# A change to a kernel

A Trainium2 kernel in raw Bass. Each change is traced through the code before it is run; then its result is given, and at the end why.

## The inputs

From the reference program:

~~~python
kernel_name = 'mk_xattn_ffn_d4_seqx_r4_756ab0'
~~~

The reference program's inputs, by name, type and shape:

~~~text
x: float32 [16, 256, 256]
ctx_2048: float32 [16, 256, 512]
itok_Bx1_68_817: int32 [16, 1]
mask_BxS2_if0: int32 [16, 256]
mask_BxS2_ik0: int32 [16, 256]
mask_BxS2_fk1: float32 [16, 256]
L0_xattn_b: float32 [256]
L0_ffn_router_w: float32 [256, 8]
L0_ffn_w1: float32 [8, 256, 1024]
L0_ffn_w2: float32 [8, 1024, 256]
L0_ffn_bias: float32 [1, 1, 256]
L1_xattn_W_in: float32 [256, 256]
L1_xattn_b_in: float32 [256]
L1_xattn_g_res: float32 [256]
L1_xattn_g_init: float32 [512]
L1_ffn_gate_w: float32 [8, 256]
L1_ffn_w_gate: float32 [8, 256, 352]
L1_ffn_w_up: float32 [8, 256, 352]
L1_ffn_w_down: float32 [8, 352, 256]
L1_ffn_sw_gate: float32 [256, 352]
L1_ffn_sw_up: float32 [256, 352]
L1_ffn_sw_down: float32 [352, 256]
L1_ffn_shared_gate_w: float32 [1, 256]
L2_xattn_b: float32 [1]
L2_ffn_n1_w: float32 [256]
L2_ffn_n2_w: float32 [256]
L2_ffn_wq: float32 [256, 256]
L2_ffn_wk: float32 [256, 256]
L2_ffn_wv: float32 [256, 256]
L2_ffn_wo: float32 [256, 256]
L2_ffn_qn_w: float32 [16]
L2_ffn_kn_w: float32 [16]
L2_ffn_gate_w: float32 [4, 256]
L2_ffn_e0_up: float32 [512, 256]
L2_ffn_e0_down: float32 [256, 512]
L2_ffn_e1_w1: float32 [512, 256]
L2_ffn_e1_w2: float32 [512, 256]
L2_ffn_e1_down: float32 [256, 512]
L2_ffn_e2_l1: float32 [512, 256]
L2_ffn_e2_l2: float32 [512, 512]
L2_ffn_e2_l3: float32 [512, 512]
L2_ffn_e2_l4: float32 [256, 512]
L2_ffn_e3_down: float32 [256, 256]
L2_ffn_e3_up: float32 [512, 256]
L2_ffn_e3_out: float32 [256, 512]
L3_xattn_W_src: float32 [512, 512]
L3_xattn_b_src: float32 [512]
L3_xattn_W_tgt: float32 [256, 256]
L3_xattn_b_tgt: float32 [256]
L3_xattn_W_out: float32 [256, 512]
L3_xattn_b_out: float32 [256]
L3_ffn_weight: float32 [256, 256]
L3_ffn_bias: float32 [256]
~~~

## The kernel

This version passes the check below. Parts that the changes do not touch are left out, as marked.

~~~python
from contextlib import ExitStack
import numpy as np
import concourse.bass as bass
from concourse import mybir
P = 128
F32 = mybir.dt.float32
BF16 = mybir.dt.bfloat16
I32 = mybir.dt.int32
U32 = mybir.dt.uint32
ALU = mybir.AluOpType
ACT = mybir.ActivationFunctionType
AX = mybir.AxisListType
F16 = mybir.dt.float16
B, S, D = 16, 256, 256
# ... lines 15 to 32 left out
NEG = -2.0 ** 100
# ... lines 34 to 48 left out
    def sb(self, name, shape, dt=F32):
        return self.stack.enter_context(self.nc.sbuf_tensor(f"{self.name}_{name}", shape, dt))
    def ps(self, name, shape=(P, 512), dt=F32):
        return self.stack.enter_context(self.nc.psum_tensor(f"{self.name}_{name}", list(shape), dt))
    def sem(self, name):
        s = self.nc.alloc_semaphore(name=f"{self.name}_{name}")
        self.sems.append(s)
        return s
def bc(ap, n):
    return ap.unsqueeze(2).to_broadcast([ap.shape[0], ap.shape[1], n])
class Norm:
    NQ = 4
    GQ = NT // NQ
    def __init__(self, nc, g, src, out, kind="ln", scale=1.0, rms_out=None, gain=None, turned=None,
                 live=None):
        self.live = live
        self.nc, self.g, self.src, self.out, self.kind, self.scale = nc, g, src, out, kind, scale
# ... lines 66 to 84 left out
    def statistics(self, dve, q):
        nc, ts = self.nc, range(q * self.GQ, (q + 1) * self.GQ)
        for t in ts:
            nc.vector.bn_stats(self.stats[:, t, :], self.src[:, t, :]).then_inc(self.stats_done, 1)
# ... lines 89 to 92 left out
        g = slice(q * self.GQ, (q + 1) * self.GQ)
# ... lines 94 to 101 left out
    def second(self, dve, q):
        if self.double:
            nc, g = self.nc, slice(q * self.GQ, (q + 1) * self.GQ)
# ... lines 105 to 109 left out
    def apply(self, dve, q):
        nc, g = self.nc, slice(q * self.GQ, (q + 1) * self.GQ)
# ... lines 112 to 123 left out
        for t in range(q * self.GQ, (q + 1) * self.GQ):
            if self.kind == "rms":
                m = nc.vector.scalar_tensor_tensor(self.out[:, t, :], self.src[:, t, :], first[:, t:t + 1],
                                                   self.gain_sb[:, :], ALU.mult, ALU.mult)
            else:
                m = nc.vector.tensor_scalar(self.out[:, t, :], self.src[:, t, :], self.mv[:, t, 0:1],
                                            first[:, t:t + 1], ALU.subtract, ALU.mult)
            if self.rms_out is not None:
                m = nc.vector.tensor_scalar(self.rms_out[:, t, :], self.src[:, t, :], self.mv[:, t, 0:1],
# ... lines 133 to 142 left out
    def on_vector(self, dve, before=lambda dve, q: None):
# ... lines 144 to 157 left out
    def root(self, pool, which, q):
        if which == 0 or self.double:
            g = slice(q * self.GQ, (q + 1) * self.GQ)
# ... lines 161 to 164 left out
    def on_pool(self, pool, before=lambda pool, q: None):
# ... lines 166 to 176 left out
        self.root(pool, 1, 3)
    def on_sync(self, sp):
        if self.gain is not None:
            sp.dma_start(self.gain_sb[:, :], self.gain.to_broadcast([P, D])).then_inc(self.gain_in, 16)
    def on_tensor(self, pe):
        v = self.out if self.rms_out is None else self.rms_out
        for n in range(NT // TB if self.turned else 0):
            pe.wait_ge(self.normed, (n + 1) * TB)
            if n >= 4:
                pe.wait_ge(self.t_lo, n - 3)
            for u in range(TB):
                for k in range(KD):
                    m = pe.transpose(self.ps[n % 4][:, k, u, :], v[:, n * TB + u, k * P:k * P + P],
                                     self.g.ident[:, :])
            m.then_inc(self.t_turned, 1)
    def on_scalar(self, act):
        for n in range(NT // TB if self.turned else 0):
            act.wait_ge(self.t_turned, n + 1)
            self.nc.scalar.activation(self.turned[0][:, :, n * S:(n + 1) * S],
                                      self.ps[n % 4][:, :, :, :].rearrange("p k u q -> p k (u q)"), ACT.Copy
                                      ).then_inc(self.t_hi, 1)
def norm_stage(nc, name, norm):
    with Stage(nc, name) as st:
        norm.place(st)
        with nc.Block() as block:
            @block.sync
            def _(sp):
                norm.on_sync(sp)
            @block.vector
            def _(dve):
                norm.on_vector(dve)
            @block.gpsimd
            def _(pool):
                norm.on_pool(pool)
            @block.tensor
            def _(pe):
                norm.on_tensor(pe)
            @block.scalar
            def _(act):
                norm.on_scalar(act)
def attention_stage(nc, g, name, heads, kv, q_res, out_res, keys=None, causal=False, clears=()):
    dh = D // heads
    rows = 1024 // heads
    per = P // rows
    aux = 3 * dh
    vw = 2 * dh
    G = P // vw
    HALF = heads // 2
    NH = 2 * B
    N = B * heads
    LAG = heads + 1
    RING, VR, NPF = 6, 5, 3 * G
    BACK_AT, MAX_AT, TURN_AT = (1, 2, 6) if heads == 16 else (1, 1, 3)
    COPY_AT, DIV_AT = (4, 3) if heads == 16 else (2, 3)
    SUM_AT, SUM_OF = (6, 3) if heads == 16 else (0, 4)
    key_to = [P, S] if causal else [S, S]
    s_at = [0, key_to[0]]
    query_from = [0, P] if causal else [0, 0]
    t_at = [0, S]
    used = sum(key_to)
    bias = None if keys is None else g.bias[keys]
    with Stage(nc, name) as st:
        kvb = st.sb("kv", [P, 2, TB, 2 * D])
        qs = [st.sb(f"qs{i}", [P, TB, heads, rows], F16) for i in range(2)]
        ks = [st.sb(f"ks{i}", [P, TB, heads, rows], F16) for i in range(2)]
        va = [st.sb(f"va{r}", [P, TB, heads, vw]) for r in range(VR)]
        qT = [st.sb(f"qT{i}", [P, 4, S], F16) for i in range(RING)]
        kT = [st.sb(f"kT{i}", [P, 4, S], F16) for i in range(RING)]
        mx = [st.sb(f"mx{i}", [P, TB, HALF]) for i in range(2)]
        nm = [st.sb(f"nm{i}", [P, TB, HALF]) for i in range(2)]
        nmT = [st.sb(f"nmT{i}", [HALF, S], F16) for i in range(2)]
        oT = [st.sb(f"oT{i}", [P, 2, S]) for i in range(2)]
        pf = [st.sb(f"pf{i}", [P, TB * S]) for i in range(NPF)]
        rs = st.sb("rs", [P, 2 * TB, G])
        on = [st.sb(f"on{i}", [P, TB, P]) for i in range(2)]
        ident_h = st.sb("ident_h", [P, P], F16)
        S_ps = [st.ps(f"S{i}") for i in range(2)]
        ST_ps = [st.ps(f"ST{i}") for i in range(2)]
        O_ps = [st.ps(f"O{i}", [P, 2, S]) for i in range(2)]
        MH_ps = [st.ps(f"M{i}", [P, 8, P], F16) for i in range(2)]
# ... lines 257 to 265 stand in the diff
        chunks, q_turned, k_turned = st.sem("chunks"), st.sem("q_turned"), st.sem("k_turned")
        scored, maxed = st.sem("scored"), st.sem("maxed")
        nm_set, nm_turned, nm_rows = st.sem("nm_set"), st.sem("nm_turned"), st.sem("nm_rows")
        nm_in = [st.sem(f"nm_in{i}") for i in range(2)]
        scoredT, probs, weighed = st.sem("scoredT"), st.sem("probs"), st.sem("weighed")
        summed, o_back, o_recip = st.sem("summed"), st.sem("o_back"), st.sem("o_recip")
        o_mul, o_done = st.sem("o_mul"), st.sem("o_done")
        if clears:
            per_step = [c.shape[0] // B // P for c in clears]
# ... lines 275 to 281 stand in the diff
                    yield j, i, j * HALF + i
        with nc.Block() as block:
            @block.sync
            def _(sp):
                for j, i, n in slots():
                    b = (j + 6) // 2
                    if i == 0 and j % 2 == 0 and 0 <= b < B:
                        if b >= 2:
                            sp.wait_ge(v_set, b - 1)
                        sp.dma_start(kvb[:, b % 2, :, :], kv[b, :, :].rearrange("(t p) d -> p t d", p=P)
                                     ).then_inc(kv_in[b % 2], 16)
                    b = j // 2
                    if clears and i == 0 and j % 2 == 0 and 0 <= b < B:
                        if b == 0:
                            sp.wait_ge(zeros_set, 1)
                        for c, m, done in zip(clears, per_step, cleared):
                            sp.dma_start(c[b * m * P:(b + 1) * m * P, :].rearrange("(p r) d -> p r d", p=P),
                                         zeros[:, 0:m, :]).then_inc(done, 16)
                    h = j - 1
                    if i == COPY_AT and 0 <= h < NH:
                        sp.wait_ge(nm_rows, h + 1)
                        for a in range(per):
                            row = a * rows + aux + 2
                            sp.dma_start(qT[h % RING][row:row + 1, 0:HALF // per, :], nmT[h % 2][a:HALF:per, :]
                                         ).then_inc(nm_in[h % 2], 16)
                for i in range(len(clears)):
                    sp.wait_ge(cleared[i], 16 * B)
            @block.gpsimd
            def _(pool):
                for s in (*qs, *ks):
                    nc.gpsimd.memset(s[:, :, :, :], 0.0).then_inc(consts, 1)
                nc.gpsimd.tensor_copy(ident_h[:, :], g.ident[:, :]).then_inc(consts, 1)
                pool.wait_ge(consts, 5)
                for s in ks:
                    nc.gpsimd.memset(s[:, :, :, aux + 2:aux + 3], -1.0).then_inc(consts, 1)
                if bias:
# ... lines 318 to 330 stand in the diff
                    q = q_res[:, b * TB:(b + 1) * TB, :].rearrange("p t (h d) -> p t h d", d=dh)
                    k = kvb[:, b % 2, :, 0:D].rearrange("p t (h d) -> p t h d", d=dh)
                    v = kvb[:, b % 2, :, D:2 * D].rearrange("p t (h d) -> p t h d", d=dh)
                    sq, sk = qs[b % 2], ks[b % 2]
                    pool.wait_ge(kv_in[b % 2], (b // 2 + 1) * 16)
                    if b >= 2:
                        pool.wait_ge(chunks, 4 * (b - 1))
                    nc.gpsimd.tensor_copy(sq[:, :, :, 0:dh], q).then_inc(k_hi, 1)
                    nc.gpsimd.tensor_copy(sk[:, :, :, 0:dh], k).then_inc(k_hi, 1)
                    if bias:
                        for r in range(2):
                            nc.gpsimd.tensor_copy(
                                sk[:, :, :, aux + r],
                                bias[r][:, b * TB:(b + 1) * TB].unsqueeze(2).to_broadcast([P, TB, heads]))
                    pool.wait_ge(k_hi, 2 * b + 2)
                    nc.gpsimd.tensor_copy(sq[:, :, :, dh:2 * dh], sq[:, :, :, 0:dh])
                    nc.gpsimd.tensor_copy(sk[:, :, :, 2 * dh:3 * dh], sk[:, :, :, 0:dh])
                    nc.gpsimd.tensor_tensor(out=sq[:, :, :, 2 * dh:3 * dh], in0=q, in1=sq[:, :, :, 0:dh],
                                            op=ALU.subtract)
                    nc.gpsimd.tensor_tensor(out=sk[:, :, :, dh:2 * dh], in0=k, in1=sk[:, :, :, 0:dh],
                                            op=ALU.subtract).then_inc(stacked, 1)
                    if b < VR:
                        pool.wait_ge(v_ones, b + 1)
                    else:
                        pool.wait_ge(weighed, 4 * (b - VR + 1))
                    nc.gpsimd.tensor_copy(va[b % VR][:, :, :, 0:dh], v).then_inc(v_set, 1)
                def add(h):
                    b = h // 2
                    x = g.x[:, b * TB:(b + 1) * TB, h % 2 * P:h % 2 * P + P]
                    pool.wait_ge(o_mul, h + 1)
                    nc.gpsimd.tensor_tensor(out=x, in0=x, in1=on[h % 2][:, :, :], op=ALU.add).then_inc(o_done, 1)
                for j, i, n in slots():
                    b = (j + 4) // 2
                    if i == 0 and j % 2 == 0 and 0 <= b < B:
                        stack(b)
                    if i == HALF - 1 and out_res is None and 0 <= j - 4 < NH:
                        add(j - 4)
# ... lines 368 to 373 stand in the diff
                    if u == 0:
                        if n % HALF == 0:
                            pe.wait_ge(q_turned, h + 1)
                            pe.wait_ge(k_turned, h + 1)
                        if n >= 2:
                            pe.wait_ge(maxed, n - 1)
                    m = pe.matmul(S_ps[n % 2][:, s_at[u]:s_at[u] + key_to[u]],
# ... lines 381 to 388 stand in the diff
                    h = n // HALF
                    j, r0 = n % HALF // per, n % per * rows
                    if u == 0:
                        if n % HALF == 0:
                            pe.wait_ge(nm_in[h % 2], (h // 2 + 1) * 16 * per)
                        if n >= 2:
                            pe.wait_ge(probs, n - 1)
                    m = pe.matmul(ST_ps[n % 2][:, t_at[u]:t_at[u] + S - query_from[u]],
# ... lines 397 to 404 stand in the diff
                    h, b = w // 2, w // 4
                    if c == 0:
                        pe.wait_ge(probs, (w + 1) * G)
                        if w % 4 == 0:
                            pe.wait_ge(v_set, b + 1)
                        if w % 2 == 0 and h >= 2:
                            pe.wait_ge(summed, h - 1)
                    for lane in range(G):
                        n = w * G + lane
                        m = pe.matmul(O_ps[h % 2][lane * vw:(lane + 1) * vw, w % 2, query_from[c]:S],
                                      va[b % VR][:, c, n % heads, :],
                                      pf[n % NPF][:, t_at[c]:t_at[c] + S - query_from[c]],
                                      start=(c == 0), stop=(c == TB - 1))
                    if c == TB - 1:
                        m.then_inc(weighed, 1)
                def turn(h):
                    b = h // 2
                    pe.wait_ge(stacked, b + 1)
                    if h >= 3:
                        pe.wait_ge(nm_rows, h - 2)
                    if h >= 6:
                        pe.wait_ge(o_mul, h - 5)
                    if h:
                        pe.wait_ge(q_turned, h)
                        pe.wait_ge(k_turned, h)
                    for i, s in enumerate((qs[b % 2], ks[b % 2])):
                        s = s[:, :, :, :].rearrange("p t h r -> p t (h r)")
                        for c in range(4):
                            for u in range(TB):
                                j = h % 2 * 4 + c
                                m = pe.transpose(MH_ps[i][:, c * TB + u, :], s[:, u, j * P:j * P + P], ident_h[:, :])
                        m.then_inc(chunks, 1)
                def turn_max(h):
                    pe.wait_ge(nm_set, h + 1)
                    pe.wait_ge(q_turned, min(h + 3, NH))
                    for u in range(TB):
                        m = pe.transpose(M_ps[0][0:HALF, u, :], nm[h % 2][:, u, :], g.ident[:, :])
                    m.then_inc(nm_turned, 1)
                def turn_back(h):
                    pe.wait_ge(summed, h + 1)
                    pe.wait_ge(k_turned, min(h + 6, NH))
                    if h:
                        pe.wait_ge(o_mul, h)
                    for s in range(2):
                        for u in range(TB):
                            m = pe.transpose(M_ps[1][:, s * TB + u, :], oT[h % 2][:, s, u * P:u * P + P],
                                             g.ident[:, :])
                    m.then_inc(o_back, 1)
                for j, i, n in slots():
                    for u in range(TB):
                        if 0 <= n < N:
                            score(n, u)
                        if 0 <= n - LAG < N:
                            scoreT(n - LAG, u)
                    for c in range(TB):
                        w = n - LAG - G - 1 - c * G // 2
                        if w % G == 0 and 0 <= w < N:
                            weigh(w // G, c)
                    if i == BACK_AT and 0 <= j - 4 < NH:
                        turn_back(j - 4)
                    if i == MAX_AT and 0 <= j - 1 < NH:
                        turn_max(j - 1)
                    if i == TURN_AT and 0 <= j + 2 < NH:
# ... lines 468 to 473 stand in the diff
                                         MH_ps[1][:, :, :].rearrange("p (c u) q -> p c (u q)", c=4), ACT.Copy
                                         ).then_inc(k_turned, 1)
                def copy_sums(h):
                    act.wait_ge(weighed, 2 * h + 2)
                    if h >= 2:
                        act.wait_ge(o_back, h - 1)
                    nc.scalar.activation(oT[h % 2][:, :, :], O_ps[h % 2][:, :, :], ACT.Copy).then_inc(summed, 1)
                def exps(n):
                    act.wait_ge(scoredT, n + 1)
                    if n >= NPF:
                        act.wait_ge(weighed, (n - NPF) // G + 1)
                    nc.scalar.activation(pf[n % NPF][:, 0:used], ST_ps[n % 2][:, 0:used], ACT.Exp).then_inc(probs, 1)
                for j, i, n in slots():
                    if i == 0 and 0 <= j + 1 < NH:
                        copy_keys(j + 1)
                    if i == SUM_AT and 0 <= j - SUM_OF < NH:
                        copy_sums(j - SUM_OF)
                    if 0 <= n - LAG < N:
                        exps(n - LAG)
            @block.vector
            def _(dve):
                for v in va:
                    nc.vector.memset(v[:, :, :, :], 1.0).then_inc(v_ones, 1)
                if clears:
                    nc.vector.memset(zeros[:, :, :], 0.0).then_inc(zeros_set, 1)
                def copy_queries(h):
                    dve.wait_ge(chunks, 2 * h + 1)
                    if h >= RING:
                        dve.wait_ge(scoredT, (h - RING + 1) * HALF)
                    nc.vector.tensor_copy(qT[h % RING][:, :, :],
                                          MH_ps[0][:, :, :].rearrange("p (c u) q -> p c (u q)", c=4)
                                          ).then_inc(q_turned, 1)
                def maxima(n):
                    h, i = n // HALF, n % HALF
                    dve.wait_ge(scored, n + 1)
                    if i == 0 and h >= 2:
                        dve.wait_ge(nm_set, h - 1)
                    ps = S_ps[n % 2]
                    if causal:
                        for u in range(TB):
                            m = nc.vector.tensor_reduce(mx[h % 2][:, u, i:i + 1], ps[:, s_at[u]:s_at[u] + key_to[u]],
                                                        AX.X, ALU.max)
                    else:
                        m = nc.vector.tensor_reduce(mx[h % 2][:, :, i], ps[:, :].rearrange("p (u k) -> p u k", u=TB),
                                                    AX.X, ALU.max)
                    m.then_inc(maxed, 1)
                def bound(h):
                    dve.wait_ge(maxed, (h + 1) * HALF)
                    if h >= 2:
                        dve.wait_ge(nm_turned, h - 1)
                    nc.vector.tensor_scalar(nm[h % 2][:, :, :], mx[h % 2][:, :, :], -NEG_H, NEG_H, ALU.min, ALU.max
                                            ).then_inc(nm_set, 1)
                def copy_max(h):
                    dve.wait_ge(nm_turned, h + 1)
                    if h >= 2:
                        dve.wait_ge(nm_in[h % 2], h // 2 * 16 * per)
                    nc.vector.tensor_copy(nmT[h % 2][:, :], M_ps[0][0:HALF, 0:TB, :].rearrange("p u q -> p (u q)")
                                          ).then_inc(nm_rows, 1)
                def divide(h):
                    b = h // 2
                    sums = M_ps[1][:, :, :].rearrange("p s (g e) -> p s g e", e=vw)
                    dve.wait_ge(o_back, h + 1)
                    if h:
                        dve.wait_ge(o_mul, h)
                    nc.vector.reciprocal(rs[:, :, :], sums[:, :, :, dh]).then_inc(o_recip, 1)
                    dve.wait_ge(o_recip, h + 1)
                    if out_res is None and h >= 2:
                        dve.wait_ge(o_done, h - 1)
                    for u in range(TB):
                        if out_res is None:
                            dst = on[h % 2][:, u, :]
                        else:
                            dst = out_res[:, b * TB + u, h % 2 * P:h % 2 * P + P]
                        m = nc.vector.tensor_tensor(
                            dst.rearrange("p (s g d) -> p s g d", s=2, d=dh), sums[:, u:2 * TB:TB, :, 0:dh],
                            rs[:, u:2 * TB:TB, :].unsqueeze(3).to_broadcast([P, 2, G, dh]), ALU.mult)
                    m.then_inc(o_mul, 1)
                for j, i, n in slots():
                    if i == 0 and 0 <= j - 1 < NH:
                        bound(j - 1)
# ... lines 554 to 561 left out
def load_stage(nc, g, io):
    with Stage(nc, "load") as st:
# ... lines 564 to 573 left out
        with nc.Block() as block:
# ... lines 575 to 593 left out
            def _(pool):
                nc.gpsimd.iota(pos_i[:, :], pattern=[[P, TB]], base=0, channel_multiplier=1).then_inc(iota_done, 1)
                nc.gpsimd.memset(g.ident[:, :], 0.0).then_inc(zeroed, 1)
                nc.gpsimd.memset(g.mhalf[:, :], -0.5).then_inc(zeroed, 1)
                pool.wait_ge(zeroed, 2)
                nc.gpsimd.affine_select(out=g.ident[:, :], in_=g.ident[:, :], compare_op=ALU.not_equal, fill=1.0,
# ... lines 600 to 605 left out
            def _(dve):
# ... lines 607 to 621 left out
                then(nc.vector.tensor_scalar(total[1][:, :], total[1][:, :], -1.0, -NEG, ALU.add, ALU.mult))
                then(nc.vector.tensor_scalar(total[1][:, :], total[1][:, :], b2[:, 0:1], None, ALU.add))
                then(nc.vector.tensor_scalar(total[2][:, :], g.mask[:, :], 0.0, NEG, ALU.is_equal, ALU.mult))
# ... lines 625 to 629 left out
                for i in range(3):
                    hi, lo = g.bias[i]
# ... lines 632 to 636 left out
def turn_stage(nc, g, name, src, hi, lo):
    with Stage(nc, name) as st:
        ps = [st.ps(f"ps{i}", [P, KD, TB, P]) for i in range(4)]
        turned, hi_done, lo_done = st.sem("turned"), st.sem("hi_done"), st.sem("lo_done")
        with nc.Block() as block:
            @block.tensor
            def _(pe):
                for n in range(NT // TB):
                    if n >= 4:
                        pe.wait_ge(lo_done, n - 3)
                    for u in range(TB):
                        for k in range(KD):
                            m = pe.transpose(ps[n % 4][:, k, u, :], src[:, n * TB + u, k * P:k * P + P],
                                             g.ident[:, :])
                    m.then_inc(turned, 1)
            @block.scalar
            def _(act):
                for n in range(NT // TB):
                    act.wait_ge(turned, n + 1)
                    nc.scalar.activation(hi[:, :, n * S:(n + 1) * S],
                                         ps[n % 4][:, :, :, :].rearrange("p k u q -> p k (u q)"), ACT.Copy
# ... lines 658 to 665 left out
def route_stage(nc, g, name, hi, lo, router, experts, c, kind, shared=None, bias=None, to=None):
    E = experts
    n_cols = E + (1 if shared is not None else 0)
    with Stage(nc, name) as st:
# ... lines 670 to 681 left out
        bias_sb = st.sb("bias", [P, D])
        kept, slot = st.sb("kept", [P, NT]), st.sb("slot", [P, NT])
        total, held, base = st.sb("total", [P, E]), st.sb("held", [P, E]), st.sb("base", [P, E])
# ... lines 685 to 688 left out
        R = [st.ps(f"R{i}", [P, NT, E]) for i in range(2)]
        T = [st.ps(f"T{i}", [P, NT, E]) for i in range(2)]
        loaded, consts, step = st.sem("loaded"), st.sem("consts"), st.sem("step")
        w_split, logits, exp_in, exps = st.sem("w_split"), st.sem("logits"), st.sem("exp_in"), st.sem("exps")
        oh_done, ranks, biased = st.sem("oh_done"), st.sem("ranks"), st.sem("biased")
        with nc.Block() as block:
            @block.sync
            def _(sp):
                with nc.allow_non_contiguous_dma(reason="a router's few columns"):
# ... lines 698 to 701 left out
                    if bias is not None:
                        sp.dma_start(bias_sb[:, :], bias.to_broadcast([P, D])).then_inc(loaded, 16)
            @block.gpsimd
            def _(pool):
                nc.gpsimd.iota(order_i[:, :], pattern=[[-1, E]], base=E, channel_multiplier=0).then_inc(consts, 1)
                nc.gpsimd.memset(ones_b[:, :], 1.0).then_inc(consts, 1)
                nc.gpsimd.memset(zero[:, :], 1.0).then_inc(consts, 1)
                nc.gpsimd.iota(block_i[:, :], pattern=[[1, BLOCKS]], base=0, channel_multiplier=0
                               ).then_inc(consts, 1)
                nc.gpsimd.iota(lane_i[:, :], pattern=[[1, 1]], base=0, channel_multiplier=1).then_inc(consts, 1)
                pool.wait_ge(consts, 5)
                nc.gpsimd.affine_select(out=before_b[:, :], in_=ones_b[:, :], compare_op=ALU.is_gt, fill=0.0,
                                        base=0, pattern=[[1, P]], channel_multiplier=-1).then_inc(consts, 1)
                nc.gpsimd.tensor_copy(order[:, :], order_i[:, :]).then_inc(consts, 1)
                nc.gpsimd.tensor_copy(block_no[:, :], block_i[:, :]).then_inc(consts, 1)
                nc.gpsimd.tensor_copy(lane[:, :], lane_i[:, :]).then_inc(consts, 1)
                if bias is not None:
# ... lines 719 to 723 left out
            def _(pe):
# ... lines 725 to 733 left out
                if to is not None:
                    pe.wait_ge(consts, 9)
# ... lines 736 to 747 left out
            def _(dve):
# ... lines 749 to 755 left out
                dve.wait_ge(loaded, 16 * (1 + (shared is not None) + (bias is not None)))
# ... lines 757 to 771 left out
                dve.wait_ge(consts, 9)
# ... lines 773 to 859 left out
                if bias is not None:
# ... lines 861 to 878 left out
def experts_stage(nc, g, name, hi, lo, c, experts, looped, rows_out=None, packed=None, send=None):
# ... lines 880 to 882 left out
    R = 2 if gated_any else 4
# ... lines 884 to 890 left out
    with Stage(nc, name) as st:
# ... lines 892 to 920 left out
        base = []
# ... lines 922 to 957 left out
        with nc.Block() as block:
            @block.sync
            def _(sp):
# ... lines 961 to 970 left out
                def load(n, par, ex):
# ... lines 972 to 975 left out
                    for m, ((a, b), (at, wd)) in enumerate(zip(ex.mats, places(ex))):
                        src = ex.loads[m](n)
                        full = a // P
                        w_in = first_in[m] if first(n) else later_in
                        if full:
                            sp.dma_start(wf[:, at:at + full * b].rearrange("p (k f) -> p k f", f=b),
                                         src[0:full * P, :].rearrange("(k p) f -> p k f", p=P)
                                         ).then_inc(w_in, 16)
                        if a % P:
                            sp.dma_start(wf[0:a % P, at + full * b:at + (full + 1) * b], src[full * P:a, :]
# ... lines 986 to 997 left out
            def _(pool):
# ... lines 999 to 1008 left out
                def expert(n, par, ex):
# ... lines 1010 to 1016 left out
                    for lo_c, hi_c, rows in regions(ex):
                        m = nc.gpsimd.tensor_scalar(wf[0:rows, lo_c:hi_c], wf[0:rows, lo_c:hi_c], WS, None, ALU.mult)
# ... lines 1019 to 1021 left out
                    for lo_c, hi_c, rows in regions(ex):
                        m = nc.gpsimd.tensor_copy(wh[par][0:rows, lo_c:hi_c], wf[0:rows, lo_c:hi_c])
# ... lines 1024 to 1026 left out
                    for lo_c, hi_c, rows in regions(ex):
                        m = nc.gpsimd.tensor_tensor(out=wl[par][0:rows, lo_c:hi_c], in0=wf[0:rows, lo_c:hi_c],
                                                    in1=wh[par][0:rows, lo_c:hi_c], op=ALU.subtract)
                    m.then_inc(w_step, 1)
                def regions(ex):
                    out = []
                    for (a, b), (at, _) in zip(ex.mats, places(ex)):
# ... lines 1034 to 1114 left out
            def first_regions():
                ex = experts[0][0]
                out = []
                for (a, b), (at, _) in zip(ex.mats, places(ex)):
# ... lines 1119 to 1125 left out
            def _(act):
                if packed is None:
                    for m, (count, regions) in enumerate(first_regions()):
                        act.wait_ge(first_in[m], count)
                        for c0, c1, rows in regions:
                            done = nc.scalar.activation(wh[0][0:rows, c0:c1], wf[0:rows, c0:c1], ACT.Copy, scale=WS)
# ... lines 1132 to 1154 left out
            def _(dve):
                if packed is None:
                    for m, (count, regions) in enumerate(first_regions()):
                        dve.wait_ge(first_in[m], count)
                        dve.wait_ge(w_first_hi, m + 1)
                        for c0, c1, rows in regions:
                            done = nc.vector.scalar_tensor_tensor(wl[0][0:rows, c0:c1], wf[0:rows, c0:c1], WS,
                                                                  wh[0][0:rows, c0:c1], ALU.mult, ALU.subtract)
# ... lines 1163 to 1215 left out
def linear_stage(nc, g, name, parts, spans, post, n_steps, extra=None, cols=None, stored=None):
# ... lines 1217 to 1219 left out
    with Stage(nc, name) as st:
# ... lines 1221 to 1238 left out
        with nc.Block() as block:
            @block.sync
            def _(sp):
                at = 0
                with nc.allow_non_contiguous_dma(reason="a few small vectors, turned once"):
                    for _, _, w, gain in parts:
                        n = w[0].shape[0] // P
                        c = 0
                        for v in w:
                            src = v if cols is None else v[:, cols[0]:cols[1]]
                            sp.dma_start(wf[:, at:at + n, c:c + src.shape[1]],
                                         src.rearrange("(k p) f -> p k f", p=P)).then_inc(loaded, 16)
                            c += src.shape[1]
# ... lines 1252 to 1267 left out
            def _(act):
# ... lines 1269 to 1272 left out
                nc.scalar.activation(wh[:, :, :], wf[:, :, :], ACT.Copy, scale=WS).then_inc(w_hi, 1)
# ... lines 1274 to 1320 left out
def row_vector(src, n, width):
    def extra(st):
        v = st.sb("vector", [P, width])
        return v, 1, lambda sp, loaded: sp.dma_start(
            v[:, 0:n], src.rearrange("(o a) -> o a", o=1).to_broadcast([P, n])).then_inc(loaded, 16)
    return extra
def turn_context_stage(nc, g, name, ctx, hi, lo):
    KC = DC // P
    with Stage(nc, name) as st:
# ... lines 1330 to 1333 left out
        with nc.Block() as block:
# ... lines 1335 to 1342 left out
            def _(pe):
                for t in range(NT):
# ... lines 1345 to 1348 left out
                    for k in range(KC):
                        m = pe.transpose(ps[t % 4][:, k, :], cb[t // TB % 4][:, t % TB, k * P:k * P + P],
                                         g.ident[:, :])
                    m.then_inc(turned, 1)
            @block.scalar
            def _(act):
                for t in range(NT):
                    act.wait_ge(turned, t + 1)
                    nc.scalar.activation(hi[:, :, t * P:t * P + P], ps[t % 4][:, :, :], ACT.Copy).then_inc(hi_done, 1)
# ... lines 1358 to 1363 left out
def depool_stage(nc, g, io):
    a_step = float(-np.expm1(-POOL_EPS))
    b_coef = float(np.exp(-POOL_EPS))
    with Stage(nc, "pool") as st:
# ... lines 1368 to 1389 left out
        loaded, consts, step0, turned = st.sem("loaded"), st.sem("consts"), st.sem("step0"), st.sem("turned")
# ... lines 1391 to 1397 left out
        with nc.Block() as block:
# ... lines 1399 to 1409 left out
            def _(pool):
                nc.gpsimd.iota(row_i[:, :], pattern=[[1, S]], base=0, channel_multiplier=0).then_inc(consts, 1)
                nc.gpsimd.iota(pos_i[:, :], pattern=[[P, TB]], base=0, channel_multiplier=1).then_inc(consts, 1)
                nc.gpsimd.memset(a_row[:, :], a_step).then_inc(consts, 1)
                nc.gpsimd.memset(one_row[:, :], 1.0).then_inc(consts, 1)
                nc.gpsimd.memset(ones_b[:, :], 1.0).then_inc(consts, 1)
                nc.gpsimd.memset(eye2[:, :, :], 0.0).then_inc(consts, 1)
                pool.wait_ge(consts, 6)
                nc.gpsimd.tensor_copy(row[:, :], row_i[:, :]).then_inc(consts, 1)
                nc.gpsimd.tensor_copy(pos[:, :], pos_i[:, :]).then_inc(consts, 1)
                nc.gpsimd.affine_select(out=eye2[:, :, :], in_=eye2[:, :, :], compare_op=ALU.not_equal, fill=1.0,
                                        base=0, pattern=[[P, TB], [-1, S]], channel_multiplier=1).then_inc(consts, 1)
# ... lines 1422 to 1426 left out
            def _(pe):
                pe.wait_ge(step0, 5)
                for k in range(TB):
                    m = pe.transpose(T[:, k, :], ends[:, k * P:k * P + P], g.ident[0:B, 0:B])
# ... lines 1431 to 1465 left out
            def _(act):
                for b in range(B):
# ... lines 1468 to 1470 left out
                    nc.scalar.activation(state[b % 2][:, :, :], U[b % 2][:, :, :], ACT.Copy).then_inc(copied, 1)
            @block.vector
            def _(dve):
# ... lines 1474 to 1478 left out
                dve.wait_ge(consts, 9)
# ... lines 1480 to 1621 left out
def fp8_stage(nc, g, io, xn, out):
    GQ = 8
    with Stage(nc, "fp8") as st:
        wf, wq = st.sb("wf", [P, KD, D]), st.sb("wq", [P, KD, D], BF16)
        bias = st.sb("bias", [P, D])
# ... lines 1627 to 1635 left out
        ident_b = st.sb("ident_b", [P, P], BF16)
# ... lines 1637 to 1643 left out
        with nc.Block() as block:
            @block.sync
            def _(sp):
                sp.dma_start(wf[:, :, :], io["L3_ffn_weight"].rearrange("(k p) f -> p k f", p=P)).then_inc(loaded, 16)
                sp.dma_start(bias[:, :], io["L3_ffn_bias"].rearrange("(o d) -> o d", o=1).to_broadcast([P, D])
# ... lines 1649 to 1655 left out
            def _(pool):
                nc.gpsimd.tensor_copy(ident_b[:, :], g.ident[:, :]).then_inc(ident_set, 1)
# ... lines 1658 to 1661 left out
                for t in range(0, NT, GQ):
                    nc.gpsimd.tensor_tensor(out=g.x[:, t:t + GQ, :], in0=g.x[:, t:t + GQ, :],
                                            in1=bias[:, :].unsqueeze(1).to_broadcast([P, GQ, D]), op=ALU.add
                                            ).then_inc(biased, 1)
            @block.vector
            def _(dve):
# ... lines 1668 to 1693 left out
                def rounds(dst, src, sc, v, e):
                    then(nc.vector.tensor_scalar(v, src, sc, None, ALU.mult))
# ... lines 1696 to 1718 left out
            def _(pe):
                pe.wait_ge(ident_set, 1)
                pe.wait_ge(w_rounded, 1)
                for t in range(NT + 1):
                    if t < NT:
# ... lines 1724 to 1726 left out
                        for k in range(KD):
                            m = pe.transpose(T[t % 2][:, k, :], xq[t // GQ % 2][:, t % GQ, k * P:k * P + P],
                                             ident_b[:, :])
# ... lines 1730 to 1740 left out
            def _(act):
                for t in range(NT):
# ... lines 1743 to 1745 left out
                    nc.scalar.activation(xqT[t % 2][:, :, :], T[t % 2][:, :, :], ACT.Copy).then_inc(copied, 1)
# ... lines 1747 to 1753 left out
class Send:
    GQ = 4
    def __init__(self, xn, to, rows):
        self.xn, self.to, self.rows = xn, to, rows
# ... lines 1758 to 1760 left out
    def hi_parts(self, nc, act):
        for t in range(0, NT, self.GQ):
            nc.scalar.activation(self.parts[:, t:t + self.GQ, 0:D], self.xn[:, t:t + self.GQ, :], ACT.Copy
# ... lines 1764 to 1769 left out
    def send(self, nc, pool):
        for t in range(NT):
            if t % self.GQ == 0:
                pool.wait_ge(self.s_lo, t // self.GQ + 1)
            for i in range(2):
                nc.gpsimd.indirect_dma_start(
                    self.rows[:, :], bass.IndirectOffsetOnAxis(ap=self.to.write_row[i][:, t:t + 1], axis=0),
                    self.parts[:, t, :], None, bounds_check=self.rows.shape[0] - 1, oob_is_err=False
                ).then_inc(self.sent, 16)
        pool.wait_ge(self.sent, 2 * NT * 16)
def dispatch_stage(nc, name, send, pack):
    with Stage(nc, name) as st:
        send.place(st)
        pack.place(st)
        with nc.Block() as block:
# ... lines 1785 to 1796 left out
            def _(pool):
                pack.fill(nc)
                send.send(nc, pool)
def turn_rows_stage(nc, g, name, rows, n_rows, hi, lo):
    LT = 4
    n_loads = n_rows // (LT * P)
    with Stage(nc, name) as st:
# ... lines 1804 to 1808 left out
        with nc.Block() as block:
            @block.sync
            def _(sp):
                for n in range(n_loads):
                    if n >= 4:
                        sp.wait_ge(turned, n - 3)
                    sp.dma_start(rb[n % 4][:, :, :],
                                 rows[n * LT * P:(n + 1) * LT * P, :].rearrange("(t p) d -> p t d", p=P)
                                 ).then_inc(rows_in[n % 4], 16)
            @block.gpsimd
            def _(pool):
                nc.gpsimd.tensor_copy(ident_h[:, :], g.ident[:, :]).then_inc(ident_set, 1)
# ... lines 1821 to 1835 left out
            def _(act):
                for n in range(n_loads):
                    act.wait_ge(turned, n + 1)
                    nc.scalar.activation(hi[:, :, n * LT * P:(n + 1) * LT * P],
                                         ps[n % 4][0][:, :, :, :].rearrange("p k u q -> p k (u q)"), ACT.Copy
# ... lines 1841 to 1848 left out
def combine_stage(nc, g, name, to, rows, norm):
    NB = 8
    with Stage(nc, name) as st:
# ... lines 1852 to 1855 left out
        with nc.Block() as block:
# ... lines 1857 to 1860 left out
            def _(pool):
                def gather(pool, q):
                    for n in range(q * 2 * norm.GQ, (q + 1) * 2 * norm.GQ):
                        if n >= NB:
                            pool.wait_ge(added, n - NB + 1)
                        nc.gpsimd.indirect_dma_start(
                            yb[n % NB][:, :], None, rows[:, :],
# ... lines 1868 to 1889 left out
class Pack:
# ... lines 1891 to 1903 left out
    def fill(self, nc):
        for v in self.wf:
            nc.gpsimd.memset(v[:, :], 0.0).then_inc(self.zeroed, 1)
    def move(self, sp):
# ... lines 1908 to 1911 left out
        for e in range(self.experts):
# ... lines 1913 to 1915 left out
            for (a, b), at, load in zip(self.mats, self.places, self.loads):
                src, full = load(e), a // P
                sp.dma_start(wf[:, at:at + full * b].rearrange("p (k f) -> p k f", f=b),
                             src[0:full * P, :].rearrange("(k p) f -> p k f", p=P)).then_inc(w_in, 16)
                if a % P:
                    sp.dma_start(wf[0:a % P, at + full * b:at + (full + 1) * b], src[full * P:a, :]
# ... lines 1922 to 1927 left out
    def hi_parts(self, nc, act):
        for e in range(self.experts):
# ... lines 1930 to 1932 left out
            nc.scalar.activation(self.wp[e % 2][:, 0:self.cols], self.wf[e % 2][:, :], ACT.Copy, scale=WS
# ... lines 1934 to 1951 left out
def capacity_layer(nc, g, io):
    n_rows, rows = g.rows0.shape[0], g.rows0
    results = nc.dram_tensor("results0", (n_rows, D), F32).ap()
    to = g.to[0]
    with Stage(nc, "l0q") as tmp:
        xn = tmp.sb("xn", [P, NT, D])
        with Stage(nc, "l0h") as turned:
            hi, lo = turned.sb("hi", [P, KD, NT * P], F16), turned.sb("lo", [P, KD, NT * P], F16)
            norm_stage(nc, "l0gn", Norm(nc, g, g.x, xn, turned=(hi, lo)))
            route_stage(nc, g, "l0r", hi, lo, io["L0_ffn_router_w"], E0, None, "capacity",
                        bias=io["L0_ffn_bias"].rearrange("a b d -> (a b) d"), to=to)
        pack = Pack(g.packed, GATED_MATS, [lambda e, w=w: io["L1_ffn_" + w][e, :, :]
                                           for w in ("w_gate", "w_up", "w_down")], E1)
        dispatch_stage(nc, "l0d", Send(xn, to, rows), pack)
    with Stage(nc, "l0p") as places:
        hi, lo = places.sb("hi", [P, KD, n_rows], F16), places.sb("lo", [P, KD, n_rows], F16)
        turn_rows_stage(nc, g, "l0u", rows, n_rows, hi, lo)
# ... lines 1969 to 1972 left out
def gated_layer(nc, g, io):
    n_rows, rows = g.rows1.shape[0], g.rows1
    results = nc.dram_tensor("results1", (n_rows, D), F32).ap()
    to = g.to[1]
    with Stage(nc, "l1q") as tmp:
        xn = tmp.sb("xn", [P, NT, D])
        with Stage(nc, "l1h") as turned:
# ... lines 1980 to 1986 left out
            experts_stage(nc, g, "l1s", hi, lo, c, [(shared, 0)], 0, send=Send(xn, to, rows))
    with Stage(nc, "l1b") as places:
        hi, lo = places.sb("hi", [P, KD, n_rows], F16), places.sb("lo", [P, KD, n_rows], F16)
        turn_rows_stage(nc, g, "l1u", rows, n_rows, hi, lo)
# ... lines 1991 to 1994 left out
def self_layer(nc, g, io):
    MASKED = 64
    kv = nc.dram_tensor("self_kv", (B, S, 2 * D), F32).ap()
    with Stage(nc, "l2o") as outer:
        xin = outer.sb("xin", [P, NT, D])
        with Stage(nc, "l2i") as own:
# ... lines 2001 to 2015 left out
            attention_stage(nc, g, "l2s", 16, kv, q, q, causal=True)
# ... lines 2017 to 2076 left out
def build(nc, io, out):
    g = Shared()
    with Stage(nc, "all") as st:
        g.x = st.sb("x", [P, NT, D])
        g.ident = st.sb("ident", [P, P])
        g.mhalf = st.sb("mhalf", [P, NT])
        g.mask = st.sb("mask", [P, NT])
        g.bias = [(st.sb(f"bias_hi{i}", [P, NT], F16), st.sb(f"bias_lo{i}", [P, NT], F16)) for i in range(3)]
        g.live = st.sb("live", [P, 3, B])
        g.rows0 = nc.dram_tensor("rows0", (2 * E0 * CAP, 2 * D), F16).ap()
        g.rows1 = nc.dram_tensor("rows1", (BLOCKS * BT, 2 * D), F16).ap()
# ... lines 2088 to 2137 left out
def declare(nc, inputs):
    arrays, io = {}, {}
    for name, a in laid_out(inputs).items():
        arrays[f"in_{name}"] = a
        io[name] = nc.dram_tensor(f"in_{name}", a.shape, mybir.dt.from_np(a.dtype), kind="ExternalInput").ap()
# ... lines 2143 to 2152 left out
~~~

## The check

Each version is built for the chip and then run in the instruction-level simulator with its race detector on. The run must end, and the outputs must be finite and agree with the reference within bounds. A version can fail by a data race, a semaphore race, a deadlock, NaN or inf, wrong values, a read of memory that it has not written, or a refusal by the build. The simulator fills memory that was never written with NaN and refuses most reads of bytes that still belong to an earlier tile.

## Change 1, to the kernel above

~~~diff
--- before.py
+++ after.py
@@ -257,9 +257,12 @@
         M_ps = [m[:, :, :].rearrange("p a b -> p (a b)").bitcast(F32).rearrange("p (a b) -> p a b", b=P)
                 for m in MH_ps]
         if causal:
-            mq = st.sb("mq", [P, P], BF16)
-            mk = st.sb("mk", [P, P], BF16)
-            ident_b = st.sb("ident_b", [P, P], BF16)
+            mq = st.sb("mq", [P, 2, P], BF16)
+            mk = st.sb("mk", [P, 2, P], BF16)
+            ident_b = st.sb("ident_b", [P, 2, P], BF16)
+            mf = [st.sb(f"mf{i}", [P, P], BF16) for i in range(3)]
+            masks = st.sem("masks")
+            lo_half, hi_half = slice(0, rows), slice(rows, P)
         kv_in = [st.sem(f"kv_in{i}") for i in range(2)]
         consts, v_ones = st.sem("consts"), st.sem("v_ones")
         k_hi, v_set, stacked = st.sem("k_hi"), st.sem("v_set"), st.sem("stacked")
@@ -275,7 +278,7 @@
             zeros = st.sb("zeros", [P, max(per_step), 2 * D], F16)
             zeros_set = st.sem("zeros_set")
             cleared = [st.sem(f"cleared{i}") for i in range(len(clears))]
-        n_consts = 7 + (2 if bias else 0) + (5 if causal else 0)
+        n_consts = 7 + (2 if bias else 0) + (8 if causal else 0)
         def slots():
             for j in range(-6, NH + 5):
                 for i in range(HALF):
@@ -318,13 +321,14 @@
                     for s in qs:
                         nc.gpsimd.memset(s[:, :, :, aux:aux + 2], 1.0).then_inc(consts, 1)
                 if causal:
-                    nc.gpsimd.memset(mq[:, :], 0.0).then_inc(consts, 1)
-                    nc.gpsimd.memset(mk[:, :], 0.0).then_inc(consts, 1)
-                    nc.gpsimd.tensor_copy(ident_b[:, :], g.ident[:, :]).then_inc(consts, 1)
-                    pool.wait_ge(consts, 10)
-                    nc.gpsimd.affine_select(out=mq[:, :], in_=mq[:, :], compare_op=ALU.is_ge, fill=NEG,
+                    for v in (ident_b, mq, mk):
+                        nc.gpsimd.memset(v[:, :, :], 0.0).then_inc(consts, 1)
+                    for m, v in zip(mf, (0.0, 0.0, NEG)):
+                        nc.gpsimd.memset(m[:, :], v).then_inc(consts, 1)
+                    pool.wait_ge(consts, 13)
+                    nc.gpsimd.affine_select(out=mf[0][:, :], in_=mf[0][:, :], compare_op=ALU.is_ge, fill=NEG,
                                             base=0, pattern=[[-1, P]], channel_multiplier=1).then_inc(consts, 1)
-                    nc.gpsimd.affine_select(out=mk[:, :], in_=mk[:, :], compare_op=ALU.is_ge, fill=NEG,
+                    nc.gpsimd.affine_select(out=mf[1][:, :], in_=mf[1][:, :], compare_op=ALU.is_ge, fill=NEG,
                                             base=0, pattern=[[1, P]], channel_multiplier=-1).then_inc(consts, 1)
                 pool.wait_ge(consts, n_consts)
                 def stack(b):
@@ -368,6 +372,8 @@
             @block.tensor
             def _(pe):
                 pe.wait_ge(consts, n_consts)
+                if causal:
+                    pe.wait_ge(masks, 14)
                 def score(n, u):
                     h = n // HALF
                     j, r0 = n % HALF // per, n % per * rows
@@ -381,8 +387,10 @@
                                   qT[h % RING][r0:r0 + rows, j, u * P:u * P + P],
                                   kT[h % RING][r0:r0 + rows, j, 0:key_to[u]], start=True, stop=not causal)
                     if causal:
-                        m = pe.matmul(S_ps[n % 2][:, s_at[u] + key_to[u] - P:s_at[u] + key_to[u]],
-                                      ident_b[:, :], mq[:, :], start=False, stop=True)
+                        d = s_at[u] + key_to[u] - P
+                        for z, c0, c1 in ((0, 0, P), (1, rows, P)):
+                            m = pe.matmul(S_ps[n % 2][:, d + c0:d + c1], ident_b[r0:r0 + rows, z, :],
+                                          mq[r0:r0 + rows, z, c0:c1], start=False, stop=(z == 1))
                     if u == TB - 1:
                         m.then_inc(scored, 1)
                 def scoreT(n, u):
@@ -397,8 +405,9 @@
                                   kT[h % RING][r0:r0 + rows, j, u * P:u * P + P],
                                   qT[h % RING][r0:r0 + rows, j, query_from[u]:S], start=True, stop=not causal)
                     if causal:
-                        m = pe.matmul(ST_ps[n % 2][:, t_at[u]:t_at[u] + P], ident_b[:, :], mk[:, :],
-                                      start=False, stop=True)
+                        for z, c0, c1 in ((0, 0, rows), (1, 0, P)):
+                            m = pe.matmul(ST_ps[n % 2][:, t_at[u] + c0:t_at[u] + c1], ident_b[r0:r0 + rows, z, :],
+                                          mk[r0:r0 + rows, z, c0:c1], start=False, stop=(z == 1))
                     if u == TB - 1:
                         m.then_inc(scoredT, 1)
                 def weigh(w, c):
@@ -468,6 +477,15 @@
                         turn(j + 2)
             @block.scalar
             def _(act):
+                if causal:
+                    act.wait_ge(consts, n_consts)
+                    for v, src in ((ident_b, g.ident), (mq, mf[0]), (mk, mf[1])):
+                        nc.scalar.activation(v[lo_half, 0, :], src[lo_half, :], ACT.Copy).then_inc(masks, 1)
+                        nc.scalar.activation(v[hi_half, 1, :], src[hi_half, :], ACT.Copy).then_inc(masks, 1)
+                        nc.scalar.activation(v[lo_half, 1, rows:P], src[lo_half, 0:rows], ACT.Copy).then_inc(masks, 1)
+                        nc.scalar.activation(v[hi_half, 0, 0:rows], src[hi_half, rows:P], ACT.Copy).then_inc(masks, 1)
+                    nc.scalar.activation(mq[hi_half, 0, rows:P], mf[2][hi_half, rows:P], ACT.Copy).then_inc(masks, 1)
+                    nc.scalar.activation(mk[lo_half, 1, 0:rows], mf[2][lo_half, 0:rows], ACT.Copy).then_inc(masks, 1)
                 def copy_keys(h):
                     act.wait_ge(chunks, 2 * h + 2)
                     nc.scalar.activation(kT[h % RING][:, :, :],
~~~

### Trace

1. The diff, hunk by hunk.
- Hunk 1: `mq`, `mk`, `ident_b` grow to `[P, 2, P]` BF16. New tiles `mf[0..2]` `[P, P]`, a new semaphore `masks`, and slices `lo_half`, `hi_half`.
- Hunk 2: the causal term of `n_consts` goes from 5 to 8.
- Hunk 3: GpSimd memsets six tiles, waits for 13, and runs its selects on `mf[0]` and `mf[1]`. Its copy into `ident_b` goes.
- Hunk 4: TensorE waits `masks` >= 14.
- Hunks 5 and 6: each full-height mask matmul becomes two with K = `rows`, on `S_ps` and `ST_ps`.
- Hunk 7: ScalarE fills `ident_b`, `mq`, `mk` and increments `masks`.

2. Constants. The printed causal call is `attention_stage(nc, g, "l2s", 16, kv, q, q, causal=True)`, so `keys=None` and `bias` is None. Then dh = 16, `rows` = 64, `per` = 2, HALF = 8, aux = 48, vw = 32, G = 4, LAG = 17, N = 256. `lo_half` is 0:64 and `hi_half` is 64:128.

3. Does `consts` reach the waited numbers? Four memsets of `qs`/`ks` plus `ident_h` give 5, and two memsets of -1.0 give 7. Three memsets of `ident_b`, `mq`, `mk` give 10, and three of `mf` give 13. `pool.wait_ge(consts, 13)` therefore needs every earlier increment. The two selects give 15, and `n_consts` = 7 + 0 + 8 = 15. Only GpSimd increments it, so no other increment can stand in. The wait at 13 also covers the in-place selects, whose input the memsets wrote.

4. Does `masks` reach 14? The loop has three tiles with four copies each, giving 12, and the two `mf[2]` copies give 14. All come from ScalarE, and the one waiter needs the full count. Can this close a cycle? ScalarE waits only for `consts` = 15, GpSimd's part up to 15 waits only for its own increments, and TensorE waits for both. Before its first `chunks` wait ScalarE has nothing that needs TensorE. There is no cycle.

5. Who writes the new bytes before TensorE reads them? GpSimd zeroes all of each `[P, 2, P]` tile, and `act.wait_ge(consts, n_consts)` puts ScalarE's overwrites behind that. Per tile the copies cover lo/plane 0/all, hi/plane 1/all, lo/plane 1/64:128 and hi/plane 0/0:64. The last two copies cover `mq` hi/plane 0/64:128 and `mk` lo/plane 1/0:64. No two copies overlap, so ScalarE needs no wait between them. The sources are `g.ident`, written by the load stage, and `mf`, complete at 15.

6. Operand legality. Each copy starts at partition 0 or 64 on both sides, spans 64 partitions, and has matching widths, 128 or 64. The values 0, 1 and -2^100 are exact in BF16, and ScalarE computes in fp32. The matmul has stationary `[64, 128]` and moving `[64, 64 or 128]`, both at `r0`, a legal row-tile start, with output on 128 partitions.

7. Is the query-major mask the same? `mf[0][p, f]` keeps 0 where p - f >= 0 and is NEG where f > p.
- n = 0, r0 = 0, z = 0: the identity sends partition k to query k, and `mq` is `mf[0][k, 0:128]`. Queries 0..63 are done, and the others get zero.
- z = 1, columns 64:128: `ident_b[0:64, 1, 64:128]` is `g.ident[0:64, 0:64]`, so partition k goes to query 64 + k. `mq` there is `mf[0][k, f]`, NEG where f > k, which is key 64 + f > query 64 + k. Columns 0:64 need no mask for these queries.
- n = 1, r0 = 64, z = 0: `ident_b[64 + k, 0, 0:64]` sends the row to query k. Columns 0:64 hold `mf[0][64 + k, 64 + f]`, NEG where f > k. Columns 64:128 are all NEG, as every such key follows the query.
- z = 1: partition 64 + k goes to query 64 + k, and columns 64:128 come from `mf[0]` directly. The omitted columns are unmasked.

8. And the key-major mask? `mf[1][p, f]` is NEG where key p > query f.
- r0 = 0, z = 0, columns 0:64: keys 0..63 take `mf[1][k, 0:64]`; their queries from 64 on are never masked. z = 1, all columns: keys 64 + k take NEG in 0:64 from `mf[2]` and `mf[1][k, f]` in 64:128. Both are correct.
- r0 = 64, z = 0, columns 0:64: keys k take `mf[1][64 + k, 64 + f]`, the same triangle. z = 1: keys 64 + k take `mf[1]`'s own rows over all 128 columns. Correct.
- Unselected rows receive 0 times finite numbers, hence zero, never NaN: the zero halves of `ident_b` were memset.

9. Do offsets land on the diagonal block? `score` u = 0: d = 0 + 128 - 128 = 0. For u = 1: d = 128 + 256 - 128 = 256, so columns 256:384, keys 128..255. `scoreT` uses 0 and 256, where `query_from` is 0 and 128, so each begins at the diagonal. These hold for n = 0, a middle n = 101 (r0 = 64, bank 1) and n = 255 (r0 = 64, bank 1).

10. Do the accumulate bits survive? The Trainium skill's PSUM page says a starting matmul clears bits over the whole bank and then sets its own columns on every quadrant written. Within one u the order is start, z = 0, z = 1, and TensorE completes matmuls in program order. Both mask matmuls have `start=False` and lie inside the starter's columns, so they add. The u = 1 start clears u = 0's bits only after its group is finished. Does the narrower `stop` matter? On hardware that page gives `last_mm` no effect; the earlier stop at u = 1 also covered only 128 of 256 columns, so columns without a stop were already read by `maxima`.

11. Could different row tiles meet in one bank? The PSUM page warns of that. `S_ps[n % 2]` and `r0 = n % 2 * 64` are tied, so bank 0 sees only row tile 0 and bank 1 only row tile 64. With LAG = 17 the transposed scores have the other parity, but `ST_ps` banks are separate and tied the same way. The consumers still wait on `scored` and `scoredT`, attached to the final z = 1 matmul at u = 1. The loop rebinds `m`, so `m.then_inc` is on the last one.

12. Space. Growth is 768 bytes for the doubled tiles and 768 for `mf`, 1536 per partition. The visible stage tiles come to about 104,256 bytes; with `g.x`, `xin`, `q` and the small shared tiles about 204,000 of about 212,800. Lines 2001 to 2015 and 2088 onward are left out, so the full total cannot be formed; what is printed leaves room.

13. Names. `lo_half`, `masks` and `mf` exist only if causal, and each use is under `if causal`. `stack` binds its own `v`. Nothing printed still uses the old two-dimensional forms.

14. Weighing. No printed line shows a fault; the remaining doubt is unseen space. The riskiest new access is TensorE's read of `ident_b[r0:r0 + rows, z, :]` and `mq`, filled by two engines. It is closed by `pe.wait_ge(masks, 14)` behind `act.wait_ge(consts, n_consts)`. The forecast is a pass.

Verdict before the run: it passes the check (chance of passing: 90 in 100).

### Result

The version passed the check. It also gave the right result on a Trainium2 chip.

## Why change 1 passed

A near version failed with a data race:

~~~text
RaceCondition: Serialization hazard (Pool instruction with Q7 core 4 writing SBUF partitions 64-79 then Pool instruction with Q7 core 0 writing SBUF partitions 64-79): the earlier instruction is Pool instruction #777 and engine Pool is only synchronized with Pool instructions through #775 when the current instruction issues; two Q7 cores both reading, or both writing, the same 16 SBUF partitions at the same time can corrupt data and hang the Pool engine (seen on trn2 hardware). Make the Pool engine wait for the earlier instruction's completion before it issues the current one.
Earlier instruction:
[cut]
~~~

From that version to this one:

~~~diff
--- before.py
+++ after.py
@@ -261,5 +261,6 @@
             mk = st.sb("mk", [P, 2, P], BF16)
             ident_b = st.sb("ident_b", [P, 2, P], BF16)
-            mf = [st.sb(f"mf{i}", [P, P], BF16) for i in range(2)]
+            mf = [st.sb(f"mf{i}", [P, P], BF16) for i in range(3)]
+            masks = st.sem("masks")
             lo_half, hi_half = slice(0, rows), slice(rows, P)
         kv_in = [st.sem(f"kv_in{i}") for i in range(2)]
@@ -278,5 +279,5 @@
             zeros_set = st.sem("zeros_set")
             cleared = [st.sem(f"cleared{i}") for i in range(len(clears))]
-        n_consts = 7 + (2 if bias else 0) + (19 if causal else 0)
+        n_consts = 7 + (2 if bias else 0) + (8 if causal else 0)
         def slots():
             for j in range(-6, NH + 5):
@@ -321,24 +322,13 @@
                         nc.gpsimd.memset(s[:, :, :, aux:aux + 2], 1.0).then_inc(consts, 1)
                 if causal:
-                    for m in mf:
-                        nc.gpsimd.memset(m[:, :], 0.0).then_inc(consts, 1)
-                    nc.gpsimd.memset(ident_b[:, :, :], 0.0).then_inc(consts, 1)
-                    nc.gpsimd.memset(mq[:, :, :], 0.0).then_inc(consts, 1)
-                    nc.gpsimd.memset(mk[:, :, :], 0.0).then_inc(consts, 1)
-                    pool.wait_ge(consts, 12)
+                    for v in (ident_b, mq, mk):
+                        nc.gpsimd.memset(v[:, :, :], 0.0).then_inc(consts, 1)
+                    for m, v in zip(mf, (0.0, 0.0, NEG)):
+                        nc.gpsimd.memset(m[:, :], v).then_inc(consts, 1)
+                    pool.wait_ge(consts, 13)
                     nc.gpsimd.affine_select(out=mf[0][:, :], in_=mf[0][:, :], compare_op=ALU.is_ge, fill=NEG,
                                             base=0, pattern=[[-1, P]], channel_multiplier=1).then_inc(consts, 1)
                     nc.gpsimd.affine_select(out=mf[1][:, :], in_=mf[1][:, :], compare_op=ALU.is_ge, fill=NEG,
                                             base=0, pattern=[[1, P]], channel_multiplier=-1).then_inc(consts, 1)
-                    nc.gpsimd.memset(mq[hi_half, 0, rows:P], NEG).then_inc(consts, 1)
-                    nc.gpsimd.memset(mk[lo_half, 1, 0:rows], NEG).then_inc(consts, 1)
-                    pool.wait_ge(consts, 16)
-                    for v, src in ((ident_b, g.ident), (mq, mf[0]), (mk, mf[1])):
-                        nc.gpsimd.tensor_copy(v[lo_half, 0, :], src[lo_half, :]).then_inc(consts, 1)
-                        nc.gpsimd.tensor_copy(v[hi_half, 1, :], src[hi_half, :]).then_inc(consts, 1)
-                        nc.gpsimd.tensor_copy(v[lo_half, 1, rows:P], src[lo_half, 0:rows]).then_inc(consts, 1)
-                    for v, src in ((ident_b, g.ident), (mq, mf[0]), (mk, mf[1])):
-                        m = nc.gpsimd.tensor_copy(v[hi_half, 0, 0:rows], src[hi_half, rows:P])
-                    m.then_inc(consts, 1)
                 pool.wait_ge(consts, n_consts)
                 def stack(b):
@@ -383,4 +373,6 @@
             def _(pe):
                 pe.wait_ge(consts, n_consts)
+                if causal:
+                    pe.wait_ge(masks, 14)
                 def score(n, u):
                     h = n // HALF
@@ -486,4 +478,13 @@
             @block.scalar
             def _(act):
+                if causal:
+                    act.wait_ge(consts, n_consts)
+                    for v, src in ((ident_b, g.ident), (mq, mf[0]), (mk, mf[1])):
+                        nc.scalar.activation(v[lo_half, 0, :], src[lo_half, :], ACT.Copy).then_inc(masks, 1)
+                        nc.scalar.activation(v[hi_half, 1, :], src[hi_half, :], ACT.Copy).then_inc(masks, 1)
+                        nc.scalar.activation(v[lo_half, 1, rows:P], src[lo_half, 0:rows], ACT.Copy).then_inc(masks, 1)
+                        nc.scalar.activation(v[hi_half, 0, 0:rows], src[hi_half, rows:P], ACT.Copy).then_inc(masks, 1)
+                    nc.scalar.activation(mq[hi_half, 0, rows:P], mf[2][hi_half, rows:P], ACT.Copy).then_inc(masks, 1)
+                    nc.scalar.activation(mk[lo_half, 1, 0:rows], mf[2][lo_half, 0:rows], ACT.Copy).then_inc(masks, 1)
                 def copy_keys(h):
                     act.wait_ge(chunks, 2 * h + 2)
~~~

The place most easily broken is the filling of the half-height pieces. In a Pool compute instruction the Q7 cores are counted from an operand's start partition, and the message's core numbers agree. A Pool instruction starting at 64 therefore puts core 0 on partitions 64-79, while one starting at 0 has core 4 there.

The near version waited `pool.wait_ge(consts, 12)`, issued two full-height `affine_select` instructions, then `nc.gpsimd.memset(mq[hi_half, 0, rows:P], NEG)` with no wait between. The message reports core 4 then core 0 writing 64-79, with #777 not waited for and synchronization only through #775. The pair is likely the second select and that memset. They write different tiles; the hazard is over shared partitions.

Here every printed Pool instruction of this stage's setup starts at partition 0, so each core keeps its own partitions. The pieces starting at 64 are made by `nc.scalar.activation(v[hi_half, 1, :], src[hi_half, :], ACT.Copy)` and its neighbours, which involve no Q7 cores. `act.wait_ge(consts, n_consts)`, with 15 reached by 7 + 6 + 2 increments, orders them after the memsets and selects. `pe.wait_ge(masks, 14)`, from 12 + 2 copies, orders the matmuls after them.

The trace in hindsight. The forecast was right. Steps 3 to 5 decided it: `consts` reaches 15, `masks` reaches 14, and ScalarE overwrites and TensorE reads come behind those counts. Steps 7 and 8 rightly closed the mask values.



The trace never asked which Q7 cores serve an operand starting at partition 64, so it did not see why it matters that ScalarE, and not GpSimd, makes these copies. Its step 14 names the right waits, but as ordering of fill and read only. Step 12 rested on left-out lines for the full space total; the pass settles that the tiles fit. The chip run, reported separately, settles that the half-height matmuls give the right result there.

To carry over. When a change adds GpSimd instructions on partial partition ranges, compare each operand's start partition with those of Pool instructions not yet waited for, even on different tiles; when such pieces move to another engine, recount the waits that order them after the Pool writes and before the reader.
